# A change to a kernel

A Trainium2 kernel in Tile for eight cores. Each change is traced through the code before it is run; then its result is given, and at the end why.

## The inputs

From the reference program:

~~~python
kernel_name = 'mk_hybrid_d1_jaxref_r4_1b2991'
~~~

The reference program's inputs, by name, type and shape, before any split over the cores:

~~~text
L0_attn_a_x: bfloat16 [2, 1024, 1024]
L0_attn_a_w_attn: bfloat16 [3072, 1024]
L0_attn_a_w_proj: bfloat16 [1024, 1024]
L0_attn_a_adapter_wte: bfloat16 [10, 1024]
L0_attn_a_gating: bfloat16 [1]
L0_attn_b_Wqk_w: bfloat16 [256, 1024]
L0_attn_b_Wqk_b: bfloat16 [256]
L0_attn_b_Wv_w: bfloat16 [128, 1024]
L0_attn_b_Wv_b: bfloat16 [128]
L0_attn_b_Wo_w: bfloat16 [1024, 128]
L0_attn_b_Wo_b: bfloat16 [1024]
L0_ffn_W_base: bfloat16 [1024, 1024]
L0_ffn_b_base: bfloat16 [1024]
L0_ffn_W_router: bfloat16 [8, 1024]
L0_ffn_b_router: bfloat16 [8]
L0_ffn_lora_A: bfloat16 [8, 1024, 16]
L0_ffn_lora_B: bfloat16 [8, 16, 1024]
~~~

## The kernel

This version passes the check below.

~~~python
import numpy as np
from concourse import bass, mybir
from concourse.kernels.custom_comms.operand import DstId, remote_transfer
from concourse.libnrt import (
    PhysicalAddress,
    get_dma_mask_from_physical,
    logical_to_physical_core_id,
)
F32, BF, F16 = mybir.dt.float32, mybir.dt.bfloat16, mybir.dt.float16
AF = mybir.ActivationFunctionType
ALU = mybir.AluOpType
AX = mybir.AxisListType.X
POOL = mybir.EngineType.Pool
ARMS = 256
THRESH = 115200.0
ALL = [list(range(8))]
def input_shard_spec():
    return {"L0_attn_a_x": ("core_a", None, None)}
def _phys(arm, rank):
    lg = arm.logical % 128
    return logical_to_physical_core_id(
        lg - lg % 8 + rank, arm.node_id_4 & 1, trn_type="TRN2"
    )
def _mask(src, dst, taken, want):
    free = get_dma_mask_from_physical(src, dst) & ~taken
    mine = [e for e in range(16) if free >> e & 1][:want]
    assert len(mine) == want, (src, dst, hex(free))
    return sum(1 << e for e in mine)
def _send(dst_phys, engines, sem, src, dst):
    pa = PhysicalAddress.from_phys(dst_phys)
    return remote_transfer(
        dst_ids=[DstId(rid=pa.rid, pnc=pa.pnc)],
        dma_engine_mask=engines,
        remote_sem=sem,
        src=src,
        dst=dst,
    )
def _consts():
    ident = np.eye(128, dtype=np.float32)
    rot = np.zeros((128, 128), np.float32)
    for m in range(128):
        if m % 32 < 16:
            rot[m + 16, m] = -1.0
        else:
            rot[m - 16, m] = 1.0
    theta = 1.0 / 10000.0 ** (np.arange(0, 32, 2, dtype=np.float32) / 32)
    ang = np.arange(1024, dtype=np.float32)[None, :] * theta[np.arange(128) % 16][:, None]
    blk = (np.arange(128)[:, None] // 32 == np.arange(128)[None, :] // 32)
    onesrow = np.zeros((128, 128), np.float32)
    onesrow[::32] = 1.0
    c16 = np.concatenate([ident, rot, blk.astype(np.float32), onesrow, np.cos(ang), np.sin(ang)], 1)
    inv = np.tile(1.0 / np.arange(1, 9, dtype=np.float32), (128, 1))
    c32 = np.concatenate([ident, np.ones((128, 128), np.float32), inv], 1)
    return c16.astype(np.float16), c32.astype(np.float32)
def kernel(tc, ins, outs):
    nc = tc.nc
    I = {k.replace("L0_", ""): v for k, v in ins.items()}
    out = outs[0]
    c16n, c32n = _consts()
    c16d = nc.inline_tensor(c16n, name="c16")
    c32d = nc.inline_tensor(c32n, name="c32")
    mm = nc.tensor.matmul
    V, S, G, P = nc.vector, nc.scalar, nc.gpsimd, nc.tensor
    pid = nc.partition_id()
    grp = pid % 4
    x = I["attn_a_x"]
    from contextlib import ExitStack
    with ExitStack() as es:
        sb = es.enter_context(tc.sbuf_pool(name="sb", bufs=1))
        ps = es.enter_context(tc.psum_pool(name="ps", bufs=1))
        es1 = ExitStack()
        s1 = es1.enter_context(tc.sbuf_pool(name="s1", bufs=1))
        wk = es1.enter_context(tc.sbuf_pool(name="wk1", bufs=2))
        def T(shape, dt, name):
            return sb.tile(shape, dt, name=name)
        def T1(shape, dt, name):
            return s1.tile(shape, dt, name=name)
        def W(shape, dt, tag, bufs=2):
            return wk.tile(shape, dt, name=tag, tag=tag, bufs=bufs)
        def PA(shape=(128, 512), dt=F32):
            return ps.tile(list(shape), dt, name="A", tag="A", bufs=2)
        def PB(shape=(128, 512), dt=F32):
            return ps.tile(list(shape), dt, name="B", tag="B", bufs=2)
        turn = [0]
        def PX(shape=(128, 512), dt=F32):
            turn[0] ^= 1
            return (PA, PB)[turn[0]](shape, dt)
        def PS():
            return ps.tile([128, 1024], F32, name="S", tag="S", bufs=2)
        c16 = T([128, 512], F16, "c16s")
        cs16 = T1([128, 2048], F16, "cs16")
        c32 = T([128, c32n.shape[1]], F32, "c32s")
        ident, rot = c16[:, 0:128], c16[:, 128:256]
        blk, onesr16 = c16[:, 256:384], c16[:, 384:512]
        cos, sin = cs16[:, 0:1024], cs16[:, 1024:2048]
        ident32, ones32, invk = c32[:, 0:128], c32[:, 128:256], c32[:, 256:264]
        hTa = T1([128, 8, 1024], F16, "hTa")
        waT = T1([128, 8, 768], BF, "waT")
        wan = s1.tile([128, 3, 2, 1024], BF, name="wan", tag="wan")
        xnn = [sb.tile([128, 4, 1024], BF, name=f"xn{h}", tag=f"xn{h}") for h in range(2)]
        xn = [xnn[t // 4][:, t % 4, :] for t in range(8)]
        wa = I["attn_a_w_attn"].rearrange("(s r) c -> s r c", s=3)
        xt_src = x[0]
        SY = nc.sync
        def load_x(t):
            SY.dma_start(out=xn[t], in_=xt_src[t * 128:(t + 1) * 128, :])
        def load_w(s):
            SY.dma_start(out=wan[:, s], in_=wa[s, bass.ds(grp * 256, 256), :].rearrange("(t p) c -> p t c", p=128))
        SY.dma_start(out=c16[:], in_=c16d[:, 0:512])
        load_x(0)
        load_x(1)
        load_x(2)
        load_w(1)
        load_x(3)
        load_w(0)
        SY.dma_start(out=cs16[:], in_=c16d[:, 512:2560])
        load_w(2)
        for t in range(4, 8):
            load_x(t)
        S.preload_act_table_set("natural_log_exp_and_others")
        wte = T1([10, 1024], BF, "wte")
        wr = T([8, 1024], BF, "wr")
        nc.sync.dma_start(out=wte[:], in_=I["attn_a_adapter_wte"][:, :])
        nc.sync.dma_start(out=wr[:], in_=I["ffn_W_router"][:, :])
        gat = T([128, 1], BF, "gat")
        nc.sync.dma_start(out=c32[:], in_=c32d[:, :])
        nc.sync.dma_start(out=gat[:], in_=I["attn_a_gating"][:].rearrange("(o n) -> o n", o=1).to_broadcast([128, 1]))
        wpT = sb.tile([128, 8, 1024], BF, name="wpT", tag="wpf")
        sb0 = sb
        wbT = T([128, 8, 1024], BF, "wbT")
        wqkr = T([128, 8, 256], BF, "wqkr")
        wvr = T([128, 8, 128], BF, "wvr")
        nc.sync.dma_start_transpose(out=wqkr[:], in_=I["attn_b_Wqk_w"][:, :])
        nc.sync.dma_start_transpose(out=wvr[:], in_=I["attn_b_Wv_w"][:, :])
        woN = T([128, 8, 128], BF, "woN")
        nc.sync.dma_start(out=woN[:], in_=I["attn_b_Wo_w"].rearrange("(t p) c -> p t c", p=128))
        bqk = T([1, 256], BF, "bqk")
        nc.sync.dma_start(out=bqk[:], in_=I["attn_b_Wqk_b"].rearrange("(o n) -> o n", o=1))
        bv = T([1, 128], BF, "bv")
        nc.sync.dma_start(out=bv[:], in_=I["attn_b_Wv_b"].rearrange("(o n) -> o n", o=1))
        nc.sync.dma_start_transpose(out=wpT[:], in_=I["attn_a_w_proj"][:, :])
        nc.sync.dma_start_transpose(out=wbT[:], in_=I["ffn_W_base"][:, :])
        xo = T([128, 2, 1024], BF, "xo")
        nc.sync.dma_start(
            out=xo[:], in_=x[0, bass.ds(grp * 256, 256), :].rearrange("(t p) c -> p t c", p=128)
        )
        lA = T([128, 8, 8, 16], BF, "lA")
        for c in range(8):
            nc.sync.dma_start(
                out=lA[:, c], in_=I["ffn_lora_A"][:, c * 128:(c + 1) * 128, :].rearrange("e p r -> p e r")
            )
        lB = T([128, 1024], BF, "lB")
        nc.sync.dma_start(out=lB[:], in_=I["ffn_lora_B"].rearrange("e r o -> (e r) o"))
        bb = T([128, 1024], BF, "bb")
        nc.sync.dma_start(out=bb[:], in_=I["ffn_b_base"].rearrange("(o n) -> o n", o=1).to_broadcast([128, 1024]))
        wob = T([128, 1024], BF, "wob")
        nc.sync.dma_start(out=wob[:], in_=I["attn_b_Wo_b"].rearrange("(o n) -> o n", o=1).to_broadcast([128, 1024]))
        brt = T([128, 8], BF, "brt")
        nc.sync.dma_start(out=brt[:], in_=I["ffn_b_router"].rearrange("(o n) -> o n", o=1).to_broadcast([128, 8]))
        identb = T([128, 128], BF, "identb")
        V.tensor_copy(identb[:], ident)
        onesrow = T([128, 128], BF, "onesrow")
        V.tensor_copy(onesrow[:], onesr16)
        oneb = T([128, 128], BF, "oneb")
        V.memset(oneb[:], 1.0)
        blk4 = T1([128, 32], BF, "blk4")
        V.tensor_copy(blk4[:], blk[:, 0:128:4])
        one1 = T([1, 256], BF, "one1")
        V.memset(one1[:], 1.0)
        eps = T([128, 1], F32, "eps")
        V.memset(eps[:], 1e-5)
        def rsqrt_eps(dst, var):
            S.activation(dst, var, AF.Ln, bias=eps[:])
            S.activation(dst, dst, AF.Exp, scale=-0.5)
        def bn(src, dst):
            st = W([128, 2, 6], F32, "bnst", 4)
            V.bn_stats(st[:, 0, :], src[:, 0:512])
            V.bn_stats(st[:, 1, :], src[:, 512:1024])
            V.bn_aggr(dst, st[:].rearrange("p a b -> p (a b)"))
        hhs, rss, mvs = {}, {}, {}
        def xstat(t):
            mvs[t] = W([128, 2], F32, "mv1", 4)
            bn(xn[t], mvs[t][:])
            rss[t] = W([128, 1], F32, "rs1", 4)
            rsqrt_eps(rss[t][:], mvs[t][:, 1:2])
        def xnorm(t):
            hhs[t] = W([128, 1024], F16, "hh", 2)
            V.tensor_scalar(hhs[t][:], xn[t], mvs[t][:, 0:1], rss[t][:], ALU.subtract, ALU.mult)
        def xtr(t, evac, alloc):
            p = alloc((128, 1024), F16)
            for c in range(8):
                P.transpose(p[:, c * 128:(c + 1) * 128], hhs[t][:, c * 128:(c + 1) * 128], ident)
            evac(hTa[:, :, t * 128:(t + 1) * 128], p[:].rearrange("p (c n) -> p c n", c=8))
        def wtile(s, t, evac):
            p = PA((128, 1024), BF)
            for c in range(8):
                P.transpose(p[:, c * 128:(c + 1) * 128], wan[:, s, t, c * 128:(c + 1) * 128], identb[:])
            col = s * 256 + t * 128
            evac(waT[:, :, col:col + 128], p[:].rearrange("p (c n) -> p c n", c=8))
        qT = T1([128, 2, 1024], F16, "qT")
        kT = T1([128, 2, 1024], F16, "kT")
        vv = T1([128, 8, 256], F16, "vv")
        qkp, qkb = {}, {}
        def qk_mm(h, which, i, half):
            col = which * 256 + i * 128
            cs = slice(512 * h, 512 * h + 512)
            key = (h, which, i)
            if half == 0:
                qkp[key] = PB()
            p = qkp[key]
            for c in range(4 * half, 4 * half + 4):
                mm(p[:], waT[:, c, col:col + 128], hTa[:, c, cs], start=(c == 0), stop=(c == 7))
            if half == 1:
                qkb[key] = W([128, 512], F16, "qb")
                (S.copy, V.tensor_copy)[h](qkb[key][:], p[:])
        def qk_rot(h, which, i):
            cs = slice(512 * h, 512 * h + 512)
            p, qb = qkp[h, which, i], qkb[h, which, i]
            mm(p[:], rot, qb[:], start=True, stop=True)
            t1 = W([128, 512], F16, "t1")
            V.tensor_tensor(t1[:], qb[:], cos[:, cs], ALU.mult)
            t2 = W([128, 512], F16, "t2")
            V.tensor_tensor(t2[:], p[:], sin[:, cs], ALU.mult)
            dst = (qT, kT)[which]
            V.tensor_tensor(dst[:, i, cs], t1[:], t2[:], ALU.add)
        def vproj(t):
            p = PB()
            ts = slice(t * 128, t * 128 + 128)
            for c in range(8):
                mm(p[:, 0:256], hTa[:, c, ts], waT[:, c, 512:768], start=(c == 0), stop=(c == 7))
            V.tensor_copy(vv[:, t, :], p[:, 0:256])
        EN = mybir.EngineType
        man = ExitStack()
        man.enter_context(tc.manual_schedule(engines={EN.PE, EN.Activation, EN.DVE, EN.Pool}))
        xstat(0)
        xnorm(0)
        xstat(1)
        xtr(0, S.copy, PA)
        xnorm(1)
        xstat(2)
        xtr(1, S.copy, PA)
        xnorm(2)
        wtile(1, 0, V.tensor_copy)
        wtile(1, 1, S.copy)
        xtr(2, S.copy, PA)
        xstat(3)
        xnorm(3)
        xtr(3, S.copy, PA)
        wtile(0, 0, V.tensor_copy)
        wtile(0, 1, S.copy)
        for half in range(2):
            qk_mm(0, 1, 0, half)
        for half in range(2):
            qk_mm(0, 0, 0, half)
        wtile(2, 0, V.tensor_copy)
        qk_rot(0, 1, 0)
        wtile(2, 1, S.copy)
        qk_rot(0, 0, 0)
        vproj(0)
        vproj(1)
        wteT = T1([128, 8, 128], BF, "wteT")
        wrT = T([128, 8, 8], BF, "wrT")
        akb = T([128, 2, 128], F16, "akb")
        avb = T([128, 2, 128], F16, "avb")
        def adapter_kv():
            V.memset(wteT[:], 0.0)
            p = PB((128, 1024), BF)
            for c in range(8):
                P.transpose(p[:, c * 16:c * 16 + 10], wte[:, c * 128:(c + 1) * 128], identb[0:10, 0:10])
                P.transpose(p[:, 256 + c * 8:256 + c * 8 + 8], wr[:, c * 128:(c + 1) * 128], identb[0:8, 0:8])
            pv = p[:, 0:128].rearrange("p (c n) -> p c n", c=8)
            for j in range(4):
                V.tensor_copy(wteT[:, :, 32 * j:32 * j + 10], pv[:, :, 0:10])
            V.tensor_copy(wrT[:], p[:, 256:320].rearrange("p (c n) -> p c n", c=8))
            for i in range(2):
                p = PB()
                for c in range(8):
                    mm(p[:, 0:128], waT[:, c, 256 + i * 128:384 + i * 128], wteT[:, c, :], start=(c == 0), stop=(c == 7))
                V.tensor_tensor(akb[:, i, :], p[:, 0:128], blk, ALU.mult)
            p = PB()
            for c in range(8):
                mm(p[:, 0:256], wteT[:, c, :], waT[:, c, 512:768], start=(c == 0), stop=(c == 7))
            for i in range(2):
                V.tensor_tensor(avb[:, i, :], p[:, i * 128:(i + 1) * 128], blk, ALU.mult)
        ya = T1([128, 2, 1024], F16, "ya")
        def adapter(h):
            pa = W([128, 32, 32], F16, "pa", 1)
            V.memset(pa[:], 0.0)
            sa = PS()
            for u in range(4):
                q0 = (4 * h + u) * 128
                for i in range(2):
                    mm(sa[:, (u * 2 + i) * 128:(u * 2 + i + 1) * 128], qT[:, i, q0:q0 + 128], akb[:, i, :],
                       start=True, stop=True)
            sv = sa[:].rearrange("p (g n) -> p g n", n=32)[:, :, 0:10]
            mx = W([128, 32], F32, "amx", 1)
            V.tensor_reduce(mx[:], sv, AX, ALU.max)
            sx = W([128, 32, 10], F32, "asx", 1)
            V.tensor_tensor(sx[:], sv, mx[:].rearrange("p (g o) -> p g o", o=1).to_broadcast([128, 32, 10]), ALU.subtract)
            ex = W([128, 32, 10], F32, "aex", 1)
            S.activation(ex[:], sx[:], AF.Exp, scale=1.0 / 32.0)
            sm = W([128, 32], F32, "asm", 1)
            V.tensor_reduce(sm[:], ex[:], AX, ALU.add)
            rc = W([128, 32], F32, "arc", 1)
            V.reciprocal(rc[:], sm[:])
            rg = W([128, 32], F32, "arg", 1)
            V.tensor_scalar(rg[:], rc[:], gat[:, 0:1], None, ALU.mult)
            V.tensor_tensor(pa[:, :, 0:10], ex[:], rg[:].rearrange("p (g o) -> p g o", o=1).to_broadcast([128, 32, 10]), ALU.mult)
            pat = PB((128, 1024), F16)
            for u in range(4):
                for i in range(2):
                    g0 = (u * 2 + i) * 4
                    P.transpose(pat[:, i * 512 + u * 128:i * 512 + (u + 1) * 128],
                                pa[:, g0:g0 + 4, :].rearrange("p g n -> p (g n)"), ident)
            pas = W([128, 1024], F16, "pas", 1)
            V.tensor_copy(pas[:], pat[:])
            for i in range(2):
                p = PB()
                mm(p[:], avb[:, i, :], pas[:, i * 512:(i + 1) * 512], start=True, stop=True)
                S.copy(ya[:, i, h * 512:(h + 1) * 512], p[:])
        yT = T([128, 4, 2, 256], F16, "yT")
        yA = T([128, 8, 256], F16, "yA")
        kvA = T([128, 4, 1024], F16, "kvA")
        def slow_tiles():
            slow = s1.tile([128, 6144], BF, name="slow", tag="wan")
            mwide, mrow = slow[:, 0:1920], slow[:, 3072:5120].rearrange("p (i q) -> p i q", i=2)
            mt = slow[:, 2048:3072].rearrange("p (t n) -> p t n", t=8)
            G.memset(mwide, 0.0)
            G.affine_select(
                mwide, mwide, pattern=[[-1, 1920]], compare_op=ALU.is_ge, fill=-1e30,
                base=896, channel_multiplier=1,
            )
            G.memset(mt, 0.0)
            return mwide, mt, T1([128, 16, 4], F32, "mxa"), mrow
        def max_pass(i, mwide, mt, mxa, mrow):
            for qt in range(8):
                L = (qt + 1) * 128
                for j in range(4):
                    r = slice(32 * j, 32 * j + 32)
                    s = PS()
                    for k0 in range(0, L, 512):
                        n = min(512, L - k0)
                        mm(s[:, k0:k0 + n], qT[r, i, qt * 128:qt * 128 + 128], kT[r, i, k0:k0 + n],
                           start=True, stop=True)
                    dm = W([128, 1024], BF, "dm", 2)
                    V.tensor_tensor_reduce(
                        dm[:, 0:L], s[:, 0:L], mwide[:, 896 - 128 * qt:896 - 128 * qt + L], 1.0, -1e30,
                        ALU.add, ALU.max, mxa[:, i * 8 + qt, j:j + 1],
                    )
            V.tensor_scalar(mt.rearrange("p t (j n) -> p t j n", n=32)[:, :, :, 0], mxa[:, i * 8:i * 8 + 8, :],
                            -1.0, None, ALU.mult)
            pt = PA((128, 1024), BF)
            for qt in range(8):
                P.transpose(pt[:, qt * 128:qt * 128 + 128], mt[:, qt, :], identb[:])
            V.tensor_copy(mrow[:, i, :], pt[:])
        def attn(i, Q, mrow):
            yp, dp = PA(), PA()
            nkb = 4 * Q + 4
            for kb in range(nkb):
                q0 = max(512 * Q, 128 * kb)
                w = 512 * (Q + 1) - q0
                o = q0 - 512 * Q
                ks = slice(kb * 128, kb * 128 + 128)
                pts = []
                for jj in range(2):
                    s = PS()
                    for j2 in range(2):
                        j = 2 * jj + j2
                        r = slice(32 * j, 32 * j + 32)
                        mm(s[:, j2 * 512:j2 * 512 + w], kT[r, i, ks], qT[r, i, q0:q0 + w], start=True, stop=False)
                        mm(s[:, j2 * 512:j2 * 512 + w], onesrow[r, :], mrow[r, i, q0:q0 + w], start=False, stop=True)
                    pt = W([128, 2, 512], BF, "pt", 7)
                    S.activation(pt[:, :, 0:w], s[:].rearrange("p (j q) -> p j q", j=2)[:, :, 0:w], AF.Exp,
                                 scale=float(32 ** -0.5))
                    if q0 == 128 * kb:
                        G.affine_select(pt[:, :, 0:128], pt[:, :, 0:128], pattern=[[0, 2], [1, 128]],
                                        compare_op=ALU.is_ge, fill=0.0, base=0, channel_multiplier=-1)
                    pts.append(pt)
                for lhs_ones, acc in ((False, yp), (True, dp)):
                    for j in range(4):
                        r = slice(32 * j, 32 * j + 32)
                        l = oneb[:, 0:32] if lhs_ones else vv[:, kb, i * 128 + 32 * j:i * 128 + 32 * j + 32]
                        mm(acc[r, o:512], l, pts[j // 2][:, j % 2, 0:w], start=(kb == 0), stop=(kb == nkb - 1))
            rc = W([128, 512], F32, "rc", 1)
            V.reciprocal(rc[:], dp[:])
            yn = W([128, 512], F32, "ys", 1)
            V.tensor_tensor(yn[:], yp[:], rc[:], ALU.mult)
            cs = slice(512 * Q, 512 * Q + 512)
            G.tensor_tensor(yT[:, 2 * Q:2 * Q + 2, i, :], yn[:].rearrange("p (d q) -> p d q", d=2),
                            ya[:, i, cs].rearrange("p (d q) -> p d q", d=2), ALU.add)
        def attn_fast(i, Q, fill, last=False):
            nkb = 4 * Q + 4
            yp, dp = PA(), PA()
            todo = []
            def av(kb, pts, o, w):
                for acc in (yp, dp):
                    for j in range(4):
                        vc = i * 128 + 32 * j
                        l = oneb[:, 0:32] if acc is dp else vv[:, kb, vc:vc + 32]
                        mm(acc[32 * j:32 * j + 32, o:512], l, pts[j // 2][:, j % 2, 0:w],
                           start=(kb == 0), stop=(kb == nkb - 1))
            for kb in range(nkb):
                q0 = max(512 * Q, 128 * kb)
                w = 512 * (Q + 1) - q0
                pts = []
                for jj in range(2):
                    s = PS()
                    for j2 in range(2):
                        r = slice(64 * jj + 32 * j2, 64 * jj + 32 * j2 + 32)
                        mm(s[:, j2 * 512:j2 * 512 + w], kT[r, i, kb * 128:kb * 128 + 128], qT[r, i, q0:q0 + w],
                           start=True, stop=True)
                    pt = W([128, 2, 512], BF, "pt", 7)
                    S.activation(pt[:, :, 0:w], s[:].rearrange("p (j q) -> p j q", j=2)[:, :, 0:w], AF.Exp,
                                 scale=float(32 ** -0.5))
                    if q0 == 128 * kb:
                        G.affine_select(pt[:, :, 0:128], pt[:, :, 0:128], pattern=[[0, 2], [1, 128]],
                                        compare_op=ALU.is_ge, fill=0.0, base=0, channel_multiplier=-1)
                    pts.append(pt)
                    fill()
                todo.append((kb, pts, q0 - 512 * Q, w))
                if len(todo) > 2:
                    av(*todo.pop(0))
            while todo:
                av(*todo.pop(0))
            yv = yT[:, 2 * Q:2 * Q + 2, i, :]
            rc = W([128, 512], F32, "rc", 1)
            ys = W([128, 512], F32, "ys", 1)
            if last:
                S.activation(rc[:], dp[:], AF.Ln)
                S.activation(rc[:], rc[:], AF.Exp, scale=-1.0)
                V.tensor_tensor(ys[:], yp[:], rc[:], ALU.mult)
                return lambda: V.tensor_tensor(yv, ys[:].rearrange("p (d q) -> p d q", d=2),
                                               ya[:, i, 512 * Q:512 * Q + 512].rearrange("p (d q) -> p d q", d=2), ALU.add)
            V.tensor_copy(rc[:], dp[:])
            V.tensor_copy(ys[:], yp[:])
            V.reciprocal(rc[:], rc[:])
            V.tensor_tensor(yv, ys[:].rearrange("p (d q) -> p d q", d=2), rc[:].rearrange("p (d q) -> p d q", d=2), ALU.mult)
            return lambda: V.tensor_tensor(yv, yv, ya[:, i, 512 * Q:512 * Q + 512].rearrange("p (d q) -> p d q", d=2), ALU.add)
        ec = ExitStack()
        cc = ec.enter_context(tc.collective(replica_groups=ALL, shared_outs=[yA[:], kvA[:]], sems=2, alternate_barrier_sems=True))
        woP = s1.tile([128, 8, 256], BF, name="woP", tag="wan")
        wqk2 = sb.tile([128, 2, 8, 8, 32], BF, name="wqk2", tag="xn0")
        wvo = sb.tile([128, 4096], BF, name="wvo", tag="xn1")
        wq2, wk2 = wqk2[:, 0], wqk2[:, 1]
        wv2 = wvo[:, 0:2048].rearrange("p (c h e) -> p c h e", c=8, h=8)
        woT = wvo[:, 2048:4096].rearrange("p (i o) -> p i o", i=2)
        bias2 = T([1, 3, 8, 32], BF, "bias2")
        def prep_wo():
            G.memset(woP[:], 0.0)
            G.tensor_copy(woP[:].rearrange("p t (h e) -> p t h e", e=32)[:, :, :, 0:16],
                          woN[:].rearrange("p t (h e) -> p t h e", e=16))
        def prep_woT(i):
            p = PB((128, 1024), BF)
            for t in range(8):
                P.transpose(p[:, t * 128:(t + 1) * 128], woP[:, t, i * 128:(i + 1) * 128], identb[:])
            V.tensor_copy(woT[:, i, :], p[:])
        def prep_qk(n):
            raw = wqkr[:].rearrange("p c (h e two) -> p (c h) e two", e=16, two=2)
            w2 = (wq2, wk2)[n]
            G.memset(w2, 0.0)
            G.tensor_copy(w2.rearrange("p c h e -> p (c h) e")[:, :, 0:16], raw[:, :, :, n])
        def prep_v():
            G.memset(wvo[:, 0:2048], 0.0)
            G.tensor_copy(wv2.rearrange("p c h e -> p (c h) e")[:, :, 0:16],
                          wvr[:].rearrange("p c (h e) -> p (c h) e", e=16))
        def prep_b():
            G.memset(bias2[:], 0.0)
            for n in range(2):
                G.tensor_copy(bias2[0:1, n, :, 0:16], bqk[0:1, :].rearrange("p (h e two) -> p h e two", e=16, two=2)[:, :, :, n])
            G.tensor_copy(bias2[0:1, 2, :, 0:16], bv[0:1, :].rearrange("p (h e) -> p h e", e=16))
        nmx = W([128, 2], F32, "nmx", 1)
        okf = T1([1, 1], mybir.dt.int32, "okf")
        def norms(h):
            p = PB()
            cs = slice(512 * h, 512 * h + 512)
            for n, (m, i) in enumerate(((qT, 0), (qT, 1), (kT, 0), (kT, 1))):
                sq = W([128, 512], BF, "sq", 2)
                V.tensor_tensor(sq[:], m[:, i, cs], m[:, i, cs], ALU.mult)
                mm(p[32 * n:32 * n + 32, :], blk4[:], sq[:], start=True, stop=True)
            V.tensor_reduce(nmx[:, h:h + 1], p[:], AX, ALU.max)
        def bound():
            nm1 = W([128, 1], F32, "nm1", 1)
            V.tensor_tensor(nm1[:], nmx[:, 0:1], nmx[:, 1:2], ALU.max)
            p = PB()
            mm(p[0:1, 0:128], nm1[:], ident32, start=True, stop=True)
            nr = W([1, 128], F32, "nr", 1)
            V.tensor_copy(nr[:], p[0:1, 0:128])
            npr = W([1, 64], F32, "npr", 1)
            V.tensor_tensor(npr[:], nr[:, 0:64], nr[:, 64:128], ALU.mult)
            nx = W([1, 1], F32, "nx", 1)
            V.tensor_reduce(nx[:], npr[:], AX, ALU.max)
            V.tensor_scalar(okf[:], nx[:], THRESH, None, ALU.is_le)
        L = lambda f, *a: (lambda: f(*a))
        work = []
        def fill():
            if work:
                work.pop(0)()
        def drain():
            while work:
                work.pop(0)()
        evac4 = (S.copy, PB)
        work += [L(vproj, 2), L(vproj, 3), L(xstat, 4), L(qk_mm, 0, 1, 1, 0), L(qk_mm, 0, 1, 1, 1), L(xnorm, 4), L(xstat, 5),
                 L(qk_mm, 0, 0, 1, 0), L(qk_mm, 0, 0, 1, 1), L(qk_rot, 0, 1, 1), L(xtr, 4, *evac4), L(xnorm, 5)]
        work[:] = [(lambda g=g: [f() for f in g]) for g in (work[0:2], work[2:5], work[5:9], work[9:11], [work[11], L(qk_rot, 0, 0, 1)])]
        work += [(lambda: (xstat(6), xtr(5, *evac4))), (lambda: (xnorm(6), xstat(7), vproj(4))), (lambda: (xtr(6, *evac4), xnorm(7)))]
        fins = [attn_fast(0, 0, fill)]
        drain()
        work += [(lambda: (xtr(7, *evac4), vproj(5))), (lambda: (qk_mm(1, 0, 0, 0), qk_mm(1, 0, 0, 1))), L(vproj, 6),
                 (lambda: (qk_rot(1, 0, 0), vproj(7))), (lambda: (qk_mm(1, 1, 0, 0), qk_mm(1, 1, 0, 1))), L(prep_wo),
                 (lambda: (qk_rot(1, 1, 0), qk_mm(1, 0, 1, 0), qk_mm(1, 0, 1, 1))), L(prep_qk, 1)]
        fins.append(attn_fast(1, 0, fill))
        drain()
        work += [(lambda: (qk_rot(1, 0, 1), qk_mm(1, 1, 1, 0), qk_mm(1, 1, 1, 1))), L(prep_qk, 0), L(qk_rot, 1, 1, 1), L(adapter_kv),
                 L(prep_v), L(prep_b), L(norms, 0), L(prep_woT, 0), L(norms, 1), L(prep_woT, 1), L(adapter, 0), L(bound)]
        fins.append(attn_fast(0, 1, fill))
        drain()
        work += [L(adapter, 1)] + fins
        last = attn_fast(1, 1, fill, True)
        drain()
        last()
        man.close()
        ok = nc.values_load(okf[:], min_val=0, max_val=1)
        with tc.If(ok == 0):
            st = slow_tiles()
            for i in range(2):
                max_pass(i, *st)
                for Q in range(2):
                    attn(i, Q, st[3])
        for arm in tc.SwitchCoreId([POOL], n=ARMS):
            me = arm.logical % 8
            g, ch = me % 4, me - me % 4
            src = _phys(arm, me)
            taken, tr = 0, []
            for d in range(4):
                dst = _phys(arm, ch + d)
                m = _mask(src, dst, taken, 4)
                taken |= m
                tr.append(_send(dst, m, cc.sems[0].sem, yT[:, d], yA[:, 2 * g:2 * g + 2, :]))
            cc.remote_dma_fused(tr)
        cc.wait_inc(cc.sems[0], 16, acquire=[yA[:]])
        es1.close()
        sb = es.enter_context(tc.sbuf_pool(name="s2", bufs=1, reuse_waits="tile"))
        wk = es.enter_context(tc.sbuf_pool(name="wk2", bufs=2, reuse_waits="tile"))
        x1 = sb.tile([128, 2, 1024], F32, name="x1", tag="x13")
        for t in range(2):
            p = PS()
            for n, c in enumerate((0, 2, 4, 6, 1, 3, 5, 7)):
                for o in range(2):
                    mm(p[:, o * 512:(o + 1) * 512], yA[:, c, t * 128:(t + 1) * 128], wpT[:, c, o * 512:(o + 1) * 512],
                       start=(n == 0), stop=(n == 7))
            for o in range(2):
                os_ = slice(o * 512, (o + 1) * 512)
                V.tensor_tensor(x1[:, t, os_], p[:, os_], xo[:, t, os_], ALU.add)
        def lnT(xt, t, hT):
            m2 = W([128, 2], F32, "m2", 2)
            bn(xt, m2[:])
            rs = W([128, 1], F32, "rs", 2)
            rsqrt_eps(rs[:], m2[:, 1:2])
            h = W([128, 1024], F16, "h", 2)
            V.tensor_scalar(h[:], xt, m2[:, 0:1], rs[:], ALU.subtract, ALU.mult)
            p = PX((128, 1024), F16)
            for c in range(8):
                P.transpose(p[:, c * 128:(c + 1) * 128], h[:, c * 128:(c + 1) * 128], ident)
            V.tensor_copy(hT[:, :, t * 128:(t + 1) * 128], p[:].rearrange("p (c n) -> p c n", c=8))
        def ffn(xin, xout, tag):
            hT = W([128, 8, 256], F16, "hT", 2)
            for t in range(2):
                xb = W([128, 1024], F32, "xb", 2)
                G.tensor_tensor(xb[:], xin[:, t, :], bb[:], ALU.add)
                lnT(xin[:, t, :], t, hT)
                ts = slice(t * 128, t * 128 + 128)
                lg = PX()
                for c in range(8):
                    mm(lg[:, 0:8], hT[:, c, ts], wrT[:, c, :], start=(c == 0), stop=(c == 7))
                z = W([128, 8], F32, "z", 2)
                V.tensor_tensor(z[:], lg[:, 0:8], brt[:], ALU.add)
                zs = W([128, 8], F32, "zs", 2)
                V.max(zs[:], z[:])
                cu = W([128, 8], F32, "cu", 2)
                V.tensor_tensor_scan(cu[:], ones32[:, 0:8], zs[:], 0.0, ALU.mult, ALU.add)
                tk = W([128, 8], F32, "tk", 2)
                V.scalar_tensor_tensor(tk[:], cu[:], -1.0, invk, ALU.add, ALU.mult)
                nt = W([128, 1], F32, "nt", 2)
                V.tensor_reduce(nt[:], tk[:], AX, ALU.max, negate=True)
                wx = W([128, 8, 16], F16, "wx", 2)
                V.tensor_scalar(wx[:], z[:].rearrange("p (e o) -> p e o", o=1).to_broadcast([128, 8, 16]), nt[:], 0.0,
                                ALU.add, ALU.max)
                hA = PX()
                mm(hA[:, 0:128], wx[:].rearrange("p e r -> p (e r)"), ident, start=True, stop=True)
                wxT = W([128, 128], F32, "wxT", 2)
                S.copy(wxT[:], hA[:, 0:128])
                hB = PX()
                for c in range(8):
                    mm(hB[:, 0:128], lA[:, c].rearrange("p e r -> p (e r)"), hT[:, c, ts], start=(c == 0), stop=(c == 7))
                hw = W([128, 128], F16, "hw", 2)
                V.tensor_tensor(hw[:], hB[:, 0:128], wxT[:], ALU.mult)
                p = PS()
                for o in range(2):
                    os_ = slice(o * 512, (o + 1) * 512)
                    for c in range(8):
                        mm(p[:, os_], hT[:, c, ts], wbT[:, c, os_], start=(c == 0), stop=False)
                    mm(p[:, os_], hw[:], lB[:, os_], start=False, stop=True)
                    V.tensor_tensor(xout[:, t, os_], p[:, os_], xb[:, os_], ALU.add)
        x2 = T([128, 2, 1024], F32, "x2")
        ffn(x1, x2, "f1")
        hT = W([128, 8, 256], F16, "hT", 2)
        x2b = [W([128, 1024], F32, "xb", 2) for _ in range(2)]
        for t in range(2):
            G.tensor_tensor(x2b[t][:], x2[:, t, :], wob[:], ALU.add)
            lnT(x2[:, t, :], t, hT)
        q2 = T([128, 2, 256], F16, "q2")
        kv = T([128, 1024], F16, "kv")
        for n, w2 in ((1, wk2), (0, wq2)):
            p = PX()
            for i in range(2):
                for c in range(8):
                    mm(p[:, i * 256:(i + 1) * 256], w2[:, c, 4 * i:4 * i + 4, :].rearrange("p h e -> p (h e)"), hT[:, c, :],
                       start=(c == 0), stop=False)
                mm(p[:, i * 256:(i + 1) * 256], bias2[0:1, n, 4 * i:4 * i + 4, :].rearrange("p h e -> p (h e)"), one1[0:1, :],
                   start=False, stop=True)
            dst = kv[:, 0:512] if n == 1 else q2[:].rearrange("p i q -> p (i q)")
            S.copy(dst, p[:])
        p = PX()
        for t in range(2):
            for c in range(8):
                mm(p[:, t * 256:(t + 1) * 256], hT[:, c, t * 128:(t + 1) * 128], wv2[:, c].rearrange("p h e -> p (h e)"),
                   start=(c == 0), stop=False)
            mm(p[:, t * 256:(t + 1) * 256], one1[0:1, 0:128], bias2[0:1, 2].rearrange("p h e -> p (h e)"),
               start=False, stop=True)
        V.tensor_copy(kv[:, 512:1024], p[:])
        for arm in tc.SwitchCoreId([POOL], n=ARMS):
            me = arm.logical % 8
            g, ch = me % 4, me - me % 4
            src = _phys(arm, me)
            taken, tr = 0, []
            for d in range(4):
                dst = _phys(arm, ch + d)
                m = _mask(src, dst, taken, 4)
                taken |= m
                tr.append(_send(dst, m, cc.sems[1].sem, kv[:, :], kvA[:, g, :]))
            cc.remote_dma_fused(tr)
        cc.wait_inc(cc.sems[1], 16, acquire=[kvA[:]])
        ec.close()
        mxb = T([128, 4, 4], F32, "mxb")
        mtb = T([128, 4, 128], BF, "mtb")
        G.memset(mtb[:], 0.0)
        mrb = T([128, 2, 256], BF, "mrb")
        y2 = T([128, 2, 256], F16, "y2")
        for i in range(2):
            for qt in range(2):
                for j in range(4):
                    r = slice(32 * j, 32 * j + 32)
                    s = PS()
                    for kk in range(4):
                        mm(s[:, kk * 256:(kk + 1) * 256], q2[r, i, qt * 128:qt * 128 + 128],
                           kvA[r, kk, i * 256:(i + 1) * 256], start=True, stop=True)
                    V.tensor_reduce(mxb[:, i * 2 + qt, j:j + 1], s[:], AX, ALU.max, negate=True)
            V.tensor_copy(mtb[:, 2 * i:2 * i + 2, :].rearrange("p t (j n) -> p t j n", n=32)[:, :, :, 0], mxb[:, 2 * i:2 * i + 2, :])
            pt = PX((128, 1024), BF)
            for qt in range(2):
                P.transpose(pt[:, qt * 128:qt * 128 + 128], mtb[:, 2 * i + qt, :], identb[:])
            V.tensor_copy(mrb[:, i, :], pt[:, 0:256])
        for i in range(2):
            yp, dp = PX(), PX()
            for kk in range(4):
                pts = []
                for jj in range(2):
                    s = PS()
                    for j2 in range(2):
                        j = 2 * jj + j2
                        r = slice(32 * j, 32 * j + 32)
                        for tt in range(2):
                            c0 = j2 * 512 + tt * 256
                            mm(s[:, c0:c0 + 256], kvA[r, kk, i * 256 + tt * 128:i * 256 + tt * 128 + 128], q2[r, i, :],
                               start=True, stop=False)
                            mm(s[:, c0:c0 + 256], onesrow[r, :], mrb[r, i, :], start=False, stop=True)
                    pt = W([128, 2, 512], BF, "pt", 7)
                    S.activation(pt[:].rearrange("p a b -> p (a b)"), s[:], AF.Exp)
                    pts.append(pt)
                for lhs_ones, acc in ((False, yp), (True, dp)):
                    for tt in range(2):
                        for j in range(4):
                            r = slice(32 * j, 32 * j + 32)
                            vo = 512 + tt * 256 + i * 128 + 32 * j
                            l = oneb[:, 0:32] if lhs_ones else kvA[:, kk, vo:vo + 32]
                            mm(acc[r, 0:256], l, pts[j // 2][:, j % 2, tt * 256:(tt + 1) * 256],
                               start=(kk == 0 and tt == 0), stop=(kk == 3 and tt == 1))
            rc = W([128, 512], F32, "rc", 2)
            V.reciprocal(rc[:, 0:256], dp[:, 0:256])
            V.scalar_tensor_tensor(y2[:, i, :], yp[:, 0:256], float(128 ** -0.5), rc[:, 0:256], ALU.mult, ALU.mult)
        x3 = sb.tile([128, 2, 1024], F32, name="x3", tag="x13")
        for t in range(2):
            p = PS()
            for i in range(2):
                for o in range(2):
                    mm(p[:, o * 512:(o + 1) * 512], y2[:, i, t * 128:(t + 1) * 128], woT[:, i, o * 512:(o + 1) * 512],
                       start=(i == 0), stop=(i == 1))
            for o in range(2):
                os_ = slice(o * 512, (o + 1) * 512)
                V.tensor_tensor(x3[:, t, os_], p[:, os_], x2b[t][:, os_], ALU.add)
        x4 = T([128, 2, 1024], BF, "x4")
        ffn(x3, x4, "f2")
        fin = [sb0.tile([128, 8, 1024], BF, name="fin0", tag="wpf"), T([128, 8, 1024], BF, "fin1")]
        ov = out.rearrange("b (g t p) c -> t (b g) p c", g=4, p=128)
        with tc.collective(replica_groups=ALL, shared_outs=[fin[0][:], fin[1][:]], sems=2, alternate_barrier_sems=True) as cc:
            for t in range(2):
                for arm in tc.SwitchCoreId([POOL], n=ARMS):
                    me = arm.logical % 8
                    src, dst = _phys(arm, me), _phys(arm, 0)
                    cc.remote_dma_fused([_send(dst, get_dma_mask_from_physical(src, dst), cc.sems[t].sem, x4[:, t, :], fin[t][:, me, :])])
            for arm in tc.SwitchCoreId([POOL], n=ARMS):
                me = arm.logical % 8
                if me == 0:
                    dst = _phys(arm, 0)
                    n = sum(bin(get_dma_mask_from_physical(_phys(arm, r), dst)).count("1") for r in range(8))
                    for t in range(2):
                        cc.wait_inc(cc.sems[t], n, acquire=[fin[t][:]])
        with tc.If(pid == 0):
            for t in range(2):
                for r in range(8):
                    eng = nc.sync if r % 2 == 0 else nc.scalar
                    eng.dma_start(out=ov[t, r], in_=fin[t][:, r, :])
~~~

## The check

Each version is built for the chip and then run in the instruction-level simulator with its race detector on. The run must end, and the outputs must be finite and agree with the reference within bounds. A version can fail by a data race, a semaphore race, a deadlock, NaN or inf, wrong values, a read of memory that it has not written, or a refusal by the build. The simulator fills memory that was never written with NaN and refuses most reads of bytes that still belong to an earlier tile. Tile gives a tile its slot at its first write; tiles of one tag take their slots in the order in which the code first writes them, while other ready work may be reordered; a deadlock over slots is found when the kernel is built.

## Change 1, to the kernel above

~~~diff
--- before.py
+++ after.py
@@ -178,9 +178,19 @@
             V.bn_stats(st[:, 1, :], src[:, 512:1024])
             V.bn_aggr(dst, st[:].rearrange("p a b -> p (a b)"))
         hhs, rss, mvs = {}, {}, {}
-        def xstat(t):
-            mvs[t] = W([128, 2], F32, "mv1", 4)
-            bn(xn[t], mvs[t][:])
+        def xstat(*ts):
+            sts = []
+            for n, t in enumerate(ts):
+                st = W([128, 2, 6], F32, "bnst", 4)
+                sts.append(st)
+                mvs[t] = W([128, 2], F32, "mv1", 4)
+                V.bn_stats(st[:, 0, :], xn[t][:, 0:512])
+                if n:
+                    xrstd(ts[n - 1], sts[n - 1])
+                V.bn_stats(st[:, 1, :], xn[t][:, 512:1024])
+            return lambda: xrstd(ts[-1], sts[-1])
+        def xrstd(t, st):
+            V.bn_aggr(mvs[t][:], st[:].rearrange("p a b -> p (a b)"))
             rss[t] = W([128, 1], F32, "rs1", 4)
             rsqrt_eps(rss[t][:], mvs[t][:, 1:2])
         def xnorm(t):
@@ -192,7 +202,7 @@
                 P.transpose(p[:, c * 128:(c + 1) * 128], hhs[t][:, c * 128:(c + 1) * 128], ident)
             evac(hTa[:, :, t * 128:(t + 1) * 128], p[:].rearrange("p (c n) -> p c n", c=8))
         def wtile(s, t, evac):
-            p = PA((128, 1024), BF)
+            p = PB((128, 1024), BF)
             for c in range(8):
                 P.transpose(p[:, c * 128:(c + 1) * 128], wan[:, s, t, c * 128:(c + 1) * 128], identb[:])
             col = s * 256 + t * 128
@@ -232,22 +242,24 @@
         EN = mybir.EngineType
         man = ExitStack()
         man.enter_context(tc.manual_schedule(engines={EN.PE, EN.Activation, EN.DVE, EN.Pool}))
-        xstat(0)
+        e1 = xstat(0, 1)
         xnorm(0)
-        xstat(1)
+        e1()
+        e2 = xstat(2)
+        xnorm(1)
+        e2()
         xtr(0, S.copy, PA)
-        xnorm(1)
-        xstat(2)
         xtr(1, S.copy, PA)
+        wtile(1, 0, S.copy)
+        e3 = xstat(3)
         xnorm(2)
-        wtile(1, 0, V.tensor_copy)
-        wtile(1, 1, S.copy)
+        e3()
+        wtile(1, 1, V.tensor_copy)
         xtr(2, S.copy, PA)
-        xstat(3)
         xnorm(3)
+        wtile(0, 0, V.tensor_copy)
         xtr(3, S.copy, PA)
-        wtile(0, 0, V.tensor_copy)
-        wtile(0, 1, S.copy)
+        wtile(0, 1, V.tensor_copy)
         for half in range(2):
             qk_mm(0, 1, 0, half)
         for half in range(2):
@@ -272,33 +284,39 @@
             for j in range(4):
                 V.tensor_copy(wteT[:, :, 32 * j:32 * j + 10], pv[:, :, 0:10])
             V.tensor_copy(wrT[:], p[:, 256:320].rearrange("p (c n) -> p c n", c=8))
+        def adapter_k():
             for i in range(2):
                 p = PB()
                 for c in range(8):
                     mm(p[:, 0:128], waT[:, c, 256 + i * 128:384 + i * 128], wteT[:, c, :], start=(c == 0), stop=(c == 7))
                 V.tensor_tensor(akb[:, i, :], p[:, 0:128], blk, ALU.mult)
+        def adapter_v():
             p = PB()
             for c in range(8):
                 mm(p[:, 0:256], wteT[:, c, :], waT[:, c, 512:768], start=(c == 0), stop=(c == 7))
             for i in range(2):
                 V.tensor_tensor(avb[:, i, :], p[:, i * 128:(i + 1) * 128], blk, ALU.mult)
         ya = T1([128, 2, 1024], F16, "ya")
-        def adapter(h):
+        ad = {}
+        def adapter1(h):
             pa = W([128, 32, 32], F16, "pa", 1)
             V.memset(pa[:], 0.0)
-            sa = PS()
+            sa = PB()
             for u in range(4):
                 q0 = (4 * h + u) * 128
                 for i in range(2):
-                    mm(sa[:, (u * 2 + i) * 128:(u * 2 + i + 1) * 128], qT[:, i, q0:q0 + 128], akb[:, i, :],
-                       start=True, stop=True)
-            sv = sa[:].rearrange("p (g n) -> p g n", n=32)[:, :, 0:10]
+                    mm(sa[:, (u * 2 + i) * 40:(u * 2 + i + 1) * 40], qT[:, i, q0:q0 + 128],
+                       akb[:, i, :].rearrange("p (j n) -> p j n", n=32)[:, :, 0:10], start=True, stop=True)
+            sv = sa[:, 0:320].rearrange("p (g n) -> p g n", n=10)
             mx = W([128, 32], F32, "amx", 1)
             V.tensor_reduce(mx[:], sv, AX, ALU.max)
             sx = W([128, 32, 10], F32, "asx", 1)
             V.tensor_tensor(sx[:], sv, mx[:].rearrange("p (g o) -> p g o", o=1).to_broadcast([128, 32, 10]), ALU.subtract)
             ex = W([128, 32, 10], F32, "aex", 1)
             S.activation(ex[:], sx[:], AF.Exp, scale=1.0 / 32.0)
+            ad[h] = pa, ex
+        def adapter2(h):
+            pa, ex = ad[h]
             sm = W([128, 32], F32, "asm", 1)
             V.tensor_reduce(sm[:], ex[:], AX, ALU.add)
             rc = W([128, 32], F32, "arc", 1)
@@ -306,6 +324,8 @@
             rg = W([128, 32], F32, "arg", 1)
             V.tensor_scalar(rg[:], rc[:], gat[:, 0:1], None, ALU.mult)
             V.tensor_tensor(pa[:, :, 0:10], ex[:], rg[:].rearrange("p (g o) -> p g o", o=1).to_broadcast([128, 32, 10]), ALU.mult)
+        def adapter3(h):
+            pa, ex = ad[h]
             pat = PB((128, 1024), F16)
             for u in range(4):
                 for i in range(2):
@@ -314,10 +334,13 @@
                                 pa[:, g0:g0 + 4, :].rearrange("p g n -> p (g n)"), ident)
             pas = W([128, 1024], F16, "pas", 1)
             V.tensor_copy(pas[:], pat[:])
+            ad[h] = pas
+        def adapter4(h):
+            pas = ad[h]
             for i in range(2):
                 p = PB()
                 mm(p[:], avb[:, i, :], pas[:, i * 512:(i + 1) * 512], start=True, stop=True)
-                S.copy(ya[:, i, h * 512:(h + 1) * 512], p[:])
+                V.tensor_copy(ya[:, i, h * 512:(h + 1) * 512], p[:])
         yT = T([128, 4, 2, 256], F16, "yT")
         yA = T([128, 8, 256], F16, "yA")
         kvA = T([128, 4, 1024], F16, "kvA")
@@ -388,16 +411,16 @@
             cs = slice(512 * Q, 512 * Q + 512)
             G.tensor_tensor(yT[:, 2 * Q:2 * Q + 2, i, :], yn[:].rearrange("p (d q) -> p d q", d=2),
                             ya[:, i, cs].rearrange("p (d q) -> p d q", d=2), ALU.add)
-        def attn_fast(i, Q, fill, last=False):
+        def attn_fast(i, Q, fill, prev=None):
             nkb = 4 * Q + 4
-            yp, dp = PA(), PA()
+            acc = []
             todo = []
             def av(kb, pts, o, w):
-                for acc in (yp, dp):
+                for n in range(2):
                     for j in range(4):
                         vc = i * 128 + 32 * j
-                        l = oneb[:, 0:32] if acc is dp else vv[:, kb, vc:vc + 32]
-                        mm(acc[32 * j:32 * j + 32, o:512], l, pts[j // 2][:, j % 2, 0:w],
+                        l = oneb[:, 0:32] if n else vv[:, kb, vc:vc + 32]
+                        mm(acc[n][32 * j:32 * j + 32, o:512], l, pts[j // 2][:, j % 2, 0:w],
                            start=(kb == 0), stop=(kb == nkb - 1))
             for kb in range(nkb):
                 q0 = max(512 * Q, 128 * kb)
@@ -417,25 +440,25 @@
                                         compare_op=ALU.is_ge, fill=0.0, base=0, channel_multiplier=-1)
                     pts.append(pt)
                     fill()
+                if kb == 0:
+                    if prev:
+                        prev()
+                    acc += [PA(), PA()]
+                    yp, dp = acc
                 todo.append((kb, pts, q0 - 512 * Q, w))
                 if len(todo) > 2:
                     av(*todo.pop(0))
             while todo:
                 av(*todo.pop(0))
             yv = yT[:, 2 * Q:2 * Q + 2, i, :]
-            rc = W([128, 512], F32, "rc", 1)
-            ys = W([128, 512], F32, "ys", 1)
-            if last:
+            def unit_end():
+                rc = W([128, 512], F32, "rc", 1)
                 S.activation(rc[:], dp[:], AF.Ln)
                 S.activation(rc[:], rc[:], AF.Exp, scale=-1.0)
-                V.tensor_tensor(ys[:], yp[:], rc[:], ALU.mult)
-                return lambda: V.tensor_tensor(yv, ys[:].rearrange("p (d q) -> p d q", d=2),
-                                               ya[:, i, 512 * Q:512 * Q + 512].rearrange("p (d q) -> p d q", d=2), ALU.add)
-            V.tensor_copy(rc[:], dp[:])
-            V.tensor_copy(ys[:], yp[:])
-            V.reciprocal(rc[:], rc[:])
-            V.tensor_tensor(yv, ys[:].rearrange("p (d q) -> p d q", d=2), rc[:].rearrange("p (d q) -> p d q", d=2), ALU.mult)
-            return lambda: V.tensor_tensor(yv, yv, ya[:, i, 512 * Q:512 * Q + 512].rearrange("p (d q) -> p d q", d=2), ALU.add)
+                V.tensor_tensor(yv, yp[:].rearrange("p (d q) -> p d q", d=2), rc[:].rearrange("p (d q) -> p d q", d=2), ALU.mult)
+            def add_adapter():
+                V.tensor_tensor(yv, yv, ya[:, i, 512 * Q:512 * Q + 512].rearrange("p (d q) -> p d q", d=2), ALU.add)
+            return unit_end, add_adapter
         ec = ExitStack()
         cc = ec.enter_context(tc.collective(replica_groups=ALL, shared_outs=[yA[:], kvA[:]], sems=2, alternate_barrier_sems=True))
         woP = s1.tile([128, 8, 256], BF, name="woP", tag="wan")
@@ -446,7 +469,6 @@
         woT = wvo[:, 2048:4096].rearrange("p (i o) -> p i o", i=2)
         bias2 = T([1, 3, 8, 32], BF, "bias2")
         def prep_wo():
-            G.memset(woP[:], 0.0)
             G.tensor_copy(woP[:].rearrange("p t (h e) -> p t h e", e=32)[:, :, :, 0:16],
                           woN[:].rearrange("p t (h e) -> p t h e", e=16))
         def prep_woT(i):
@@ -457,7 +479,6 @@
         def prep_qk(n):
             raw = wqkr[:].rearrange("p c (h e two) -> p (c h) e two", e=16, two=2)
             w2 = (wq2, wk2)[n]
-            G.memset(w2, 0.0)
             G.tensor_copy(w2.rearrange("p c h e -> p (c h) e")[:, :, 0:16], raw[:, :, :, n])
         def prep_v():
             G.memset(wvo[:, 0:2048], 0.0)
@@ -490,6 +511,9 @@
             nx = W([1, 1], F32, "nx", 1)
             V.tensor_reduce(nx[:], npr[:], AX, ALU.max)
             V.tensor_scalar(okf[:], nx[:], THRESH, None, ALU.is_le)
+        G.memset(woP[:], 0.0)
+        G.memset(wqk2[:, 0], 0.0)
+        G.memset(wqk2[:, 1], 0.0)
         L = lambda f, *a: (lambda: f(*a))
         work = []
         def fill():
@@ -499,25 +523,34 @@
             while work:
                 work.pop(0)()
         evac4 = (S.copy, PB)
-        work += [L(vproj, 2), L(vproj, 3), L(xstat, 4), L(qk_mm, 0, 1, 1, 0), L(qk_mm, 0, 1, 1, 1), L(xnorm, 4), L(xstat, 5),
-                 L(qk_mm, 0, 0, 1, 0), L(qk_mm, 0, 0, 1, 1), L(qk_rot, 0, 1, 1), L(xtr, 4, *evac4), L(xnorm, 5)]
-        work[:] = [(lambda g=g: [f() for f in g]) for g in (work[0:2], work[2:5], work[5:9], work[9:11], [work[11], L(qk_rot, 0, 0, 1)])]
-        work += [(lambda: (xstat(6), xtr(5, *evac4))), (lambda: (xnorm(6), xstat(7), vproj(4))), (lambda: (xtr(6, *evac4), xnorm(7)))]
-        fins = [attn_fast(0, 0, fill)]
-        drain()
-        work += [(lambda: (xtr(7, *evac4), vproj(5))), (lambda: (qk_mm(1, 0, 0, 0), qk_mm(1, 0, 0, 1))), L(vproj, 6),
-                 (lambda: (qk_rot(1, 0, 0), vproj(7))), (lambda: (qk_mm(1, 1, 0, 0), qk_mm(1, 1, 0, 1))), L(prep_wo),
-                 (lambda: (qk_rot(1, 1, 0), qk_mm(1, 0, 1, 0), qk_mm(1, 0, 1, 1))), L(prep_qk, 1)]
-        fins.append(attn_fast(1, 0, fill))
-        drain()
-        work += [(lambda: (qk_rot(1, 0, 1), qk_mm(1, 1, 1, 0), qk_mm(1, 1, 1, 1))), L(prep_qk, 0), L(qk_rot, 1, 1, 1), L(adapter_kv),
-                 L(prep_v), L(prep_b), L(norms, 0), L(prep_woT, 0), L(norms, 1), L(prep_woT, 1), L(adapter, 0), L(bound)]
-        fins.append(attn_fast(0, 1, fill))
-        drain()
-        work += [L(adapter, 1)] + fins
-        last = attn_fast(1, 1, fill, True)
-        drain()
-        last()
+        def seq(*fs):
+            return lambda: [f() for f in fs]
+        def qkm(*a):
+            return seq(L(qk_mm, *a, 0), L(qk_mm, *a, 1))
+        def xst(t):
+            xstat(t)()
+        adds = []
+        def unit(i, Q, prev):
+            end, add = attn_fast(i, Q, fill, prev)
+            adds.append(add)
+            drain()
+            return end
+        work += [seq(L(vproj, 2), L(xst, 4)), seq(L(vproj, 3), L(xnorm, 4)), seq(qkm(0, 1, 1), L(xst, 5)),
+                 seq(L(xtr, 4, *evac4), L(xnorm, 5)), seq(qkm(0, 0, 1), L(xst, 6)),
+                 seq(L(qk_rot, 0, 1, 1), L(xtr, 5, *evac4)), L(xnorm, 6), seq(L(qk_rot, 0, 0, 1), L(xst, 7))]
+        end = unit(0, 0, None)
+        work += [seq(L(xtr, 6, *evac4), L(xnorm, 7)), L(vproj, 4), seq(L(xtr, 7, *evac4), L(vproj, 5)), qkm(1, 0, 0), L(vproj, 6),
+                 seq(L(qk_rot, 1, 0, 0), qkm(1, 1, 0)), L(vproj, 7), L(qk_rot, 1, 1, 0)]
+        end = unit(1, 0, end)
+        work += [L(prep_wo), qkm(1, 0, 1), L(prep_qk, 1), seq(L(qk_rot, 1, 0, 1), qkm(1, 1, 1)), L(prep_qk, 0), L(qk_rot, 1, 1, 1),
+                 L(adapter_kv), L(adapter_k), L(adapter_v), L(adapter1, 0), L(norms, 0), L(adapter2, 0), L(adapter3, 0),
+                 L(norms, 1), L(adapter4, 0), L(bound)]
+        end = unit(0, 1, end)
+        work += [L(prep_b), L(adapter1, 1), L(prep_v), L(prep_woT, 0), L(adapter2, 1), L(prep_woT, 1), L(adapter3, 1), L(adapter4, 1),
+                 adds[0], adds[1], adds[2]]
+        end = unit(1, 1, end)
+        end()
+        adds[3]()
         man.close()
         ok = nc.values_load(okf[:], min_val=0, max_val=1)
         with tc.If(ok == 0):
~~~

### Trace

1. The diff in order:
   - `xstat(*ts)` and `xrstd` split the statistics. Tags are `bnst` (4), `mv1` (4) and `rs1` (4).
   - `wtile` takes its PSUM tile from `PB` (tag B, bufs 2) instead of `PA` (tag A, bufs 2).
   - The start-up sequence is reordered: `hh` (2), tags A and B, and `wan`, `waT`, `hTa`.
   - The adapter is split into `adapter_kv/k/v` and `adapter1..4`. Scores go to one B tile, 8 groups of 40 columns, instead of an S tile, and `ya` is copied by V.
   - `attn_fast` allocates its two A tiles after `prev()` at kb 0. `unit_end` and `add_adapter` replace the old tail.
   - The memsets of `woP` (tag wan) and `wqk2` (tag xn0) move ahead of the units.
   - The work lists are regrouped with `seq`, `qkm`, `xst` and `unit`.

2. Statistics. `xstat(0, 1)` runs bn_stats twice on tile 0, then `V.bn_stats(st[:, 0, :], xn[1]...)`, then `xrstd(0, sts[0])`, then the second half of tile 1. `e1()` runs `xrstd(1, ...)`. `xnorm(0)` reads `mvs[0]` and `rss[0]`, both written by `xrstd(0)`. `xnorm(1)` follows `e1()`, `xnorm(2)` follows `e2()`, and `xnorm(3)` follows `e3()`. Each `bn_aggr` comes after both halves of its tile. The names and writers close.

3. `hh` has two slots. The order is xnorm 0, xnorm 1, xtr 0, xtr 1, xnorm 2, xtr 2, xnorm 3, xtr 3. `xnorm(2)` needs the slot read by `xtr(0)`, whose transposes come earlier on PE. `xnorm(3)` needs the slot of `xtr(1)`, also earlier. No cycle here.

4. Tag B at the start, in PE order: wtile(1,0) takes a first slot and wtile(1,1) the second. wtile(0,0) needs the first back, which the `S.copy` of wtile(1,0) gives. On S, that copy follows only the copies of xtr 0 and 1. wtile(0,1) needs the second back, given by the `V.tensor_copy` of wtile(1,1), which sits on V before `xnorm(3)` and waits only for earlier PE work. Tag A carries xtr 0, 1, 2, 3 and is freed by S copies. All of this closes.

5. Next come the unchanged lines after the hunk. `qk_mm(0, 1, 0, half)` has `if half == 0: qkp[key] = PB()`, so B tile X = qkp[0,1,0]. `qk_mm(0, 0, 0, half)` makes B tile Y = qkp[0,0,0]. X and Y are written first by PE after wtile(0,1), and each takes one of the two B slots once wtile(0,0) and wtile(0,1) have been evacuated by V. Both slots are now held.

6. When are X and Y free? `qk_mm` copies them to `qb` at half 1, but that is not the last access. `qk_rot` takes `p, qb = qkp[h, which, i], ...`, writes `mm(p[:], rot, qb[:], ...)` into the same tile, and V reads it in `V.tensor_tensor(t2[:], p[:], sin[:, cs], ALU.mult)`. So X is released only after `qk_rot(0, 1, 0)`, and Y only after `qk_rot(0, 0, 0)`.

7. The order printed is `wtile(2, 0, V.tensor_copy)`, `qk_rot(0, 1, 0)`, `wtile(2, 1, S.copy)`, `qk_rot(0, 0, 0)`. Could the diff have moved these lines? The start-up hunk maps old lines 232 to 253 onto new 242 to 265, an offset of +12, and the next hunk starts at 272 against 284, again +12. Nothing between them changed. So `wtile(2, 0)` now asks for a third B tile while X and Y are both live.

8. Could PE run the rotation first? `tc.manual_schedule(engines={EN.PE, EN.Activation, EN.DVE, EN.Pool})` surrounds these calls and pins PE to the written order. The first transpose of wtile(2,0) waits for a B slot. The slot waits for V's read of X in qk_rot(0,1,0), which waits for the rot matmul, which stands behind wtile(2,0) on PE. That is a closed cycle. Before the change, wtile(2,0) used tag A, whose two slots had been freed by xtr copies, so the same order was harmless.

9. Can B have a third slot? `ps.tile(..., tag="B", bufs=2)` fixes two. PSUM is also full: A 2 banks, B 2, S 2 × 2 banks, 8 in total. The cycle stands.

10. Later B use, briefly. In unit (0,0), qkm(0,1,1) holds one B tile, xtr 4 uses the other and frees it, and qkm(0,0,1) takes it. `qk_rot(0,1,1)` precedes xtr 5 in its seq, so at most two tiles are live. `adapter1` frees its B tile after the subtraction on V. No further cycle is found with slots taken from a free pool.

11. Early memsets. `G.memset(woP[:], 0.0)` takes the `wan` slot after wtile(2,1), the last reader of `wan`. `wqk2` takes xn0 after `xnorm(3)`, the last reader of tiles 0 to 3. Those readers are earlier in the program, so the order is sound. `wvo` (xn1) is first written in `prep_v`, in the last unit, after `xnorm(7)`; `prep_woT` follows it.

12. Adapter scores. Eight groups of 40 columns are 320 fp32 = 1280 bytes, inside one 2 KiB bank. `akb[...][:, :, 0:10]` gives 4 × 10 elements against 40 output columns. The counts agree and the stationary operand is unchanged. Whether the builder objects to a 3-D moving view beside a 2-D output is not shown by a printed line; the Trainium skill does not say. `ad[h]` is written before each later stage reads it.

13. Attention tail. At kb 0, `prev()` reads the old `dp` and `yp` before the new A tiles are first written. `av` is called only from kb 2, after `acc` is filled. `V.tensor_tensor(yv, yp..., rc...)` has one PSUM input, within the rule of the Trainium skill's PSUM page. `adds[2]` runs after the unit (0,1) end and after `adapter4(1)`. This closes.

14. Weighing: the only definite fault is tag B. Three B tiles are needed live at `wtile(2, 0)` with two slots, and PE order is fixed, so it occurs on every schedule. It should be found when the kernel is built, as a slot deadlock. The one competing doubt is the operand view in step 12, which would be met as a refusal. The forecast is a deadlock.

Verdict before the run: it deadlocks (chance of passing: 3 in 100).

### Result

The version deadlocked.

~~~text
concourse.bass_interp.DeadlockException: Deadlock detected!
Tile B_334 (needed by I-335, InstMatmult from kernel.py::207) is waiting for a slot of tag 'B' (without tag= or offset=, a tile's tag is its name) of pool 'ps' (bufs=2); all of that tag's slots are held by B_312, B_323.
Tile woP_398 (needed by I-404, InstMemset from kernel.py::514) is waiting for a slot of tag 'wan' of pool 's1' (bufs=1); all of that tag's slots are held by wan_118.
If the tiles on a line above must be live at the same time, raise bufs= for their tag or give some of them another tag.
Core 0, ins I-336, InstMatmult from kernel.py::207 deadlocked waiting for instruction I-335, InstMatmult from kernel.py::207 to start in instruction I-336
Core 0, ins I-337, InstMatmult from kernel.py::207 deadlocked waiting for instruction I-336, InstMatmult from kernel.py::207 to start in instruction I-337
Core 0, ins I-339, InstMatmult from kernel.py::207 deadlocked waiting for instruction I-338, InstMatmult from kernels/tile_own_5
~~~

## Trying a fix

Steps 5 to 8 found this. B_312 and B_323 are their X and Y, B_334 the tile of `wtile(2, 0)`; woP_398 waits only as a consequence, for the reads of wan_118 queued behind. The third weight block needs tag A back; `wtile(2, 1)` shares the fault and its cure.

~~~diff
--- before.py
+++ after.py
@@ -203,5 +203,5 @@
             evac(hTa[:, :, t * 128:(t + 1) * 128], p[:].rearrange("p (c n) -> p c n", c=8))
         def wtile(s, t, evac):
-            p = PB((128, 1024), BF)
+            p = (PA if s == 2 else PB)((128, 1024), BF)
             for c in range(8):
                 P.transpose(p[:, c * 128:(c + 1) * 128], wan[:, s, t, c * 128:(c + 1) * 128], identb[:])
~~~

It should pass. The two `wtile(2, t)` tiles follow four `xtr` tiles on A, each freed by an earlier `S.copy`, and are evacuated before unit (0, 0) takes its two A tiles. B then holds only X and Y until their rotations. No bank is added. The remaining doubt is a fault the deadlock hid, chiefly the 4 × 10 moving view in `adapter1`; later B tiles, counted in order, never need three slots. Chance of passing: 88 in 100.

The patched version passed the check.

The pass confirms that the slots of tag B were the fault and that the deadlock hid no second fault that the check finds, the moving view of `adapter1` included; the patched version was not run on a chip. The patch cures it, giving up B for the `s == 2` tiles. "`wtile(2, 1)` shares the fault" is false: it stands after `qk_rot(0, 1, 0)`, which frees X. Nor is A needed: by the same count `wtile(2, 0)` could keep B if it were moved behind that call, which was not run.

## Why change 1 failed

Under `tc.manual_schedule`, which includes `EN.PE`, the work that frees a slot must neither stand behind the instruction that waits for that slot, in an engine's fixed order, nor depend on work that does. With `bufs=2` and the fixed PE order the change breaks this rule, and the message names the two tiles that hold the slots. Before the change the same order was safe because `wtile` used tag A, whose slots are emptied without any of the rotations.

On a chip. The build stops while the instructions are being ordered, so no program exists and nothing reaches a chip.

The trace in hindsight. The forecast was right. Step 8 decided it, resting on steps 5 to 7. Two side remarks are false. Step 4: "follows only the copies of xtr 0 and 1". The `Ln` and `Exp` activations of `rsqrt_eps` for tiles 0, 1 and 2 also stand before that `S.copy`. Step 8: "had been freed by xtr copies". Before the change, the last two A tiles ahead of `wtile(2, 0)` were those of `wtile(0, 0)` and `wtile(0, 1)`, freed by `V.tensor_copy` and `S.copy`. Neither alters the cycle. The count of 8 banks and the 1280 bytes hold. The doubt in step 12 about the 3-D moving view is settled: the patched version keeps it and passes.

To carry over. When a tile changes tag under a manual schedule, count the tiles of the new tag that are live at each later first write. Where they fill the slots, see that the work which frees one neither stands behind that write nor depends on work that does. A tile reused as scratch, as in `qk_rot`, stays live until that last read.
